# A change to a kernel

A Trainium2 kernel in Tile for eight cores. Each change is traced through the code before it is run; then its result is given, and at the end why.

## The inputs

From the reference program:

~~~python
kernel_name = 'mk_xattn_ffn_d1_seqx_r4_360664'
~~~

The reference program's inputs, by name, type and shape, before any split over the cores:

~~~text
x: bfloat16 [4, 512, 512]
ctx_1024: bfloat16 [4, 512, 256]
L0_xattn_Wq: bfloat16 [512, 512]
L0_xattn_bq: bfloat16 [512]
L0_xattn_Wk: bfloat16 [256, 512]
L0_xattn_bk: bfloat16 [512]
L0_xattn_Wv: bfloat16 [256, 512]
L0_xattn_bv: bfloat16 [512]
L0_xattn_Wkv_dca: bfloat16 [256, 1024]
L0_xattn_bkv_dca: bfloat16 [1024]
L0_xattn_qn_w: bfloat16 [32]
L0_xattn_qn_b: bfloat16 [32]
L0_xattn_kn_w: bfloat16 [32]
L0_xattn_kn_b: bfloat16 [32]
L0_xattn_kn_dca_w: bfloat16 [32]
L0_xattn_kn_dca_b: bfloat16 [32]
L0_xattn_Wo: bfloat16 [512, 512]
L0_xattn_bo: bfloat16 [512]
L0_ffn_Wr: bfloat16 [512, 7]
L0_ffn_br: bfloat16 [7]
L0_ffn_gate_bias: bfloat16 [7]
L0_ffn_Wup: bfloat16 [7, 512, 512]
L0_ffn_bup: bfloat16 [7, 512]
L0_ffn_Wgate: bfloat16 [7, 512, 512]
L0_ffn_bgate: bfloat16 [7, 512]
L0_ffn_Wdown: bfloat16 [7, 512, 512]
L0_ffn_bdown: bfloat16 [7, 512]
L0_ffn_Wsu: bfloat16 [512, 512]
L0_ffn_bsu: bfloat16 [512]
L0_ffn_Wsg: bfloat16 [512, 512]
L0_ffn_bsg: bfloat16 [512]
L0_ffn_Wsd: bfloat16 [512, 512]
L0_ffn_bsd: bfloat16 [512]
~~~

## The kernel

This version passes the check below.

~~~python
import contextlib
import numpy as np
import ml_dtypes
import concourse.bass as bass
from concourse.libnrt import PhysicalAddress, TRN2_NUM_CORES_PER_NODE, get_dma_mask_from_physical, logical_to_physical_core_id
import concourse.tile as tile
from concourse import mybir
BF = mybir.dt.bfloat16
F32 = mybir.dt.float32
AF = mybir.ActivationFunctionType
OP = mybir.AluOpType
AX = mybir.AxisListType
C_ID, C_CEN, C_B, C_EARLY, C_MASK, C_TRI, C_ONE, C_IOTA, C_END = 0, 128, 256, 260, 260, 262, 390, 518, 646
def input_shard_spec():
    return {
        "x": (("core_a", "core_b"), "hbm", None),
        "ctx_1024": (("core_a", "core_b"), None, None),
    }
def _consts():
    p = np.arange(128)
    t = np.zeros((128, C_END), np.float32)
    t[:, C_ID:C_ID + 128] = np.eye(128)
    same = (p[:, None] // 32) == (p[None, :] // 32)
    t[:, C_CEN:C_CEN + 128] = np.eye(128) - same / 32.0
    t[:, C_TRI:C_TRI + 128] = p[:, None] <= p[None, :]
    t[:, C_ONE:C_ONE + 128] = 1.0
    t[:, C_IOTA:C_IOTA + 128] = p[None, :] + 1
    for h in range(4):
        t[:, C_B + h] = (p // 32 == h) / 32.0
    t[:, C_MASK] = p < 112
    t[:, C_MASK + 1] = p >= 112
    return t.astype(ml_dtypes.bfloat16)
def kernel(tc, ins, outs):
    nc = tc.nc
    out = outs[0]
    cst_d = nc.inline_tensor(_consts(), name="cst_tab")
    W = {k: _ap(ins["L0_xattn_" + k]) for k in ("Wq", "bq", "Wk", "bk", "Wv", "bv", "Wkv_dca", "bkv_dca",
                                          "qn_w", "qn_b", "kn_w", "kn_dca_w", "Wo", "bo")}
    F = {k: _ap(ins["L0_ffn_" + k]) for k in ("Wr", "br", "gate_bias", "Wup", "bup", "Wgate", "bgate", "Wdown",
                                         "bdown", "Wsu", "bsu", "Wsg", "bsg", "Wsd", "bsd")}
    with (
        tc.sbuf_pool(name="wts", bufs=1) as wp,
        tc.sbuf_pool(name="acts", bufs=1) as ap,
        tc.sbuf_pool(name="work", bufs=3) as kp,
        tc.psum_pool(name="ps", bufs=1) as pp,
    ):
        pre = tc.sbuf_pool(name="pre", bufs=1)
        pq = pre.__enter__()
        def big(dt=F32):
            return pp.tile([128, 2, 512], dt, name="big", tag="big", bufs=2)
        def one(shape=(128, 512), dt=F32, tag="one"):
            return pp.tile(list(shape), dt, name="one", tag=tag, bufs=4 if tag == "one" else 2)
        ubuf = [ap.tile([128, 4, 128], BF, name=f"ub{i}") for i in range(2)]
        sbuf = [ap.tile([128, 4, 128], BF, name=f"sb{i}") for i in range(2)]
        wz = ap.tile([128, 512], BF, name="wz")
        nc.vector.memset(wz[:], 0.0)
        wps = one()
        for _ in range(10):
            nc.tensor.matmul(wps[:], wz[:, 0:128], wz[:], start=True, stop=True)
        x_sb = ap.tile([128, 2, 512], BF, name="x_sb")
        y_sb = pq.tile([128, 4, 256], BF, name="y_sb")
        cst = wp.tile([128, C_EARLY], BF, name="cst")
        cst2 = wp.tile([128, C_END - C_EARLY], BF, name="cst2")
        wkv = wp.tile([128, 2, 1024], BF, name="wkv")
        wd = wp.tile([128, 2, 1024], BF, name="wd")
        wq = wp.tile([128, 4, 512], BF, name="wq")
        wo = wp.tile([128, 4, 512], BF, name="wo")
        rows = wp.tile([12, 128], BF, name="rows")
        rows2 = wp.tile([12, 128], BF, name="rows2")
        frows = wp.tile([64, 128], BF, name="frows")
        bd = wp.tile([8, 512], BF, name="bd")
        bo_row = wp.tile([1, 512], BF, name="bo_row")
        wr = wp.tile([128, 4, 16], BF, name="wr")
        rbr = wp.tile([2, 16], BF, name="rbr")
        kt = lambda a: a.rearrange("(k p) d -> p k d", p=128)
        bk_v = W["bk"].rearrange("(g hh two d) -> two g hh d", g=2, hh=4, two=2)
        bv_v = W["bv"].rearrange("(g hh two d) -> two g hh d", g=2, hh=4, two=2)
        nc.vector.memset(wr[:], 0.0)
        nc.vector.memset(rbr[:], 0.0)
        nc.vector.memset(rbr[0:1, 15:16], -3.0e38)
        big_loads = []
        def load(eng, out_ap, in_ap, behind=3):
            d = eng.dma_start(out=out_ap, in_=in_ap)
            if len(big_loads) >= behind:
                dep(tc, d, big_loads[-behind], True)
            big_loads.append(d)
        load(nc.sync, x_sb[:], x_rows(ins["x"]), 9)
        load(nc.scalar, cst[:], cst_d[:, 0:C_EARLY], 9)
        load(nc.sync, y_sb[:], kt(ins["ctx_1024"][0]), 9)
        for i in range(2):
            nc.gpsimd.dma_start(out=rows[4 + 2 * i:6 + 2 * i, :].rearrange("g (hh d) -> g hh d", hh=4),
                                in_=(bk_v, bv_v)[i][0])
        nc.gpsimd.dma_start(out=rows[8:12, :], in_=W["bkv_dca"][0:512].rearrange("(g p) -> g p", p=128))
        nc.gpsimd.dma_start(out=rows[0:4, :], in_=W["bq"].rearrange("(g p) -> g p", p=128))
        load(nc.scalar, wkv[:, :, 0:512], kt(W["Wk"]), 9)
        load(nc.sync, wq[:, :, 0:256], kt(W["Wq"][:, 0:256]), 9)
        load(nc.scalar, wd[:, :, 0:512], kt(W["Wkv_dca"][:, 0:512]), 9)
        nc.scalar.preload_act_table_set("natural_log_exp_and_others")
        for i, b in ((8, "qn_b"), (9, "kn_w"), (10, "kn_dca_w"), (11, "qn_w")):
            nc.gpsimd.dma_start(out=rows2[i:i + 1, :].rearrange("a (r d) -> a r d", r=4),
                                in_=W[b].unsqueeze(0).unsqueeze(0).to_broadcast([1, 4, 32]))
        load(nc.sync, wkv[:, :, 512:1024], kt(W["Wv"]), 9)
        load(nc.sync, wd[:, :, 512:1024], kt(W["Wkv_dca"][:, 512:1024]), 5)
        load(nc.sync, wq[:, :, 256:512], kt(W["Wq"][:, 256:512]), 4)
        load(nc.sync, cst2[:], cst_d[:, C_EARLY:C_END], 4)
        load(nc.sync, wo[:], kt(W["Wo"]), 4)
        small = []
        def later(out_ap, in_ap):
            small.append((out_ap, in_ap))
        for i, v in enumerate((bk_v, bv_v)):
            later(rows2[2 * i:2 * i + 2, :].rearrange("g (hh d) -> g hh d", hh=4), v[1])
        later(rows2[4:8, :], W["bkv_dca"][512:1024].rearrange("(g p) -> g p", p=128))
        later(bo_row[:], W["bo"].unsqueeze(0))
        later(wr[:, :, 0:7], F["Wr"].rearrange("(k p) e -> p k e", p=128))
        for o, b in ((0, "br"), (8, "br")):
            later(rbr[0:1, o:o + 7], F[b].unsqueeze(0))
        later(rbr[1:2, 8:15], F["gate_bias"].unsqueeze(0))
        later(frows[0:28, :], F["bup"].rearrange("e (g p) -> (e g) p", p=128))
        later(frows[28:32, :], F["bsu"].rearrange("(g p) -> g p", p=128))
        later(frows[32:60, :], F["bgate"].rearrange("e (g p) -> (e g) p", p=128))
        later(frows[60:64, :], F["bsg"].rearrange("(g p) -> g p", p=128))
        later(bd[0:7, :], F["bdown"][:, :])
        later(bd[7:8, :], F["bsd"].unsqueeze(0))
        def smalls(n):
            for _ in range(n):
                if small:
                    o, i = small.pop(0)
                    nc.gpsimd.dma_start(out=o, in_=i)
        smalls(3)
        wall = [wp.tile([128, 8, 4, 512], BF, name=f"wall{j}") for j in range(3)]
        wu, wg, wdn = [[w[:, (e + 7) % 8] for e in range(8)] for w in wall]
        names = [("Wsu", "Wsg", "Wsd", 7)] + [("Wup", "Wgate", "Wdown", e) for e in range(7)]
        for cols in ((0, 1), (2,)):
            for nms in names:
                e = nms[3]
                for j in cols:
                    load(nc.sync, wall[j][:, e], kt(F[nms[j]] if e == 7 else F[nms[j]][e]))
                    smalls(2)
        ident = cst[:, C_ID:C_ID + 128]
        cen = cst[:, C_CEN:C_CEN + 128]
        tri = cst2[:, C_TRI - C_EARLY:C_TRI - C_EARLY + 128]
        ones = cst2[:, C_ONE - C_EARLY:C_ONE - C_EARLY + 128]
        iota = cst2[:, C_IOTA - C_EARLY:C_IOTA - C_EARLY + 128]
        cmask = cst2[:, C_MASK - C_EARLY:C_MASK - C_EARLY + 2]
        eps = wp.tile([128, 3], F32, name="eps")
        nc.vector.memset(eps[:, 0:1], 1e-5)
        nc.vector.memset(eps[:, 1:2], 1e-6)
        nc.vector.memset(eps[:, 2:3], -1.0)
        prob = ap.tile([128, 2, 8], F32, name="prob")
        pb = ap.tile([128, 2, 8], BF, name="pb")
        nc.vector.memset(prob[:], 1.0)
        nc.vector.memset(pb[:], 1.0)
        v012 = ap.tile([128, 3, 16, 33], BF, name="v012")
        v3 = ap.tile([128, 16, 2, 33], BF, name="v3")
        nc.vector.memset(v012[:, :, :, 32:33], 1.0)
        def ln_stats(src, eps_ap, out2):
            st = kp.tile([128, 6], F32, name="st")
            nc.vector.bn_stats(out=st[:], in_=src)
            nc.vector.bn_aggr(out=out2[:, 0:2], in_=st[:])
            nc.scalar.activation(out=out2[:, 2:3], in_=out2[:, 1:2], func=AF.Ln, bias=eps_ap)
            return nc.scalar.activation(out=out2[:, 3:4], in_=out2[:, 2:3], func=AF.Exp, scale=-0.5)
        yt = pq.tile([128, 2, 512], BF, name="yt")
        xnt = pq.tile([128, 4, 256], BF, name="xnt")
        s4s = []
        for t in range(2):
            s4 = kp.tile([128, 4], F32, name="s4")
            ln_done = ln_stats(x_sb[:, t, :], eps[:, 0:1], s4)
            s4s.append(s4)
        for k in range(2):
            ps = one((128, 512), BF)
            for t in range(4):
                nc.tensor.transpose(ps[:, t * 128:(t + 1) * 128], y_sb[:, t, k * 128:(k + 1) * 128], ident)
            (nc.vector.tensor_copy if k else nc.scalar.copy)(out=yt[:, k, :], in_=ps[:])
        for t in range(2):
            s4 = s4s[t]
            xn = kp.tile([128, 512], BF, name="xn")
            ap_ins = nc.vector.tensor_scalar(out=xn[:], in0=x_sb[:, t, :], scalar1=s4[:, 0:1], scalar2=s4[:, 3:4],
                                             op0=OP.subtract, op1=OP.mult)
            ps = one((128, 4, 128), BF)
            for k in range(4):
                nc.tensor.transpose(ps[:, k, :], xn[:, k * 128:(k + 1) * 128], ident)
            (nc.scalar.copy if t else nc.vector.tensor_copy)(out=xnt[:, :, t * 128:(t + 1) * 128], in_=ps[:])
        rt = wp.tile([128, 12], F32, name="rt")
        ps = one((128, 12), BF)
        nc.tensor.transpose(ps[:], rows[:], ident[0:12, 0:12])
        nc.vector.tensor_copy(out=rt[:], in_=ps[:])
        bk_m = [rt[:, 4 + g:5 + g] for g in range(4)]
        wkv_h = wkv[:].rearrange("p k (h two d) -> p k h two d", two=2, d=32)
        wk = pq.tile([128, 2, 512], BF, name="wk")
        with tc.issue_after(ln_done.ins):
            for half in range(2):
                (nc.vector.tensor_copy if half else nc.scalar.copy)(
                    out=wk[:, :, half * 256:(half + 1) * 256].rearrange("p k (h d) -> p k h d", d=32),
                    in_=wkv_h[:, :, half * 8:(half + 1) * 8, 0, :])
        raw = pq.tile([128, 4, 768], BF, name="raw")
        ckq = pq.tile([128, 4, 768], BF, name="ckq")
        sq = pq.tile([128, 4, 768], BF, name="sq")
        kT = ap.tile([128, 4, 512], BF, name="kT")
        qT = ap.tile([128, 4, 256], BF, name="qT")
        psr = {}
        def raw_k(g):
            psr["k", g] = ps = one()
            for k in range(2):
                nc.tensor.matmul(ps[:, 0:496], wk[:, k, g * 128:(g + 1) * 128], yt[:, k, 0:496], start=(k == 0),
                                 stop=(k == 1))
        def raw_k_out(g):
            nc.scalar.activation(out=raw[:, g, 0:496], in_=psr["k", g][:, 0:496], func=AF.Identity, bias=bk_m[g])
        def raw_q(g):
            psr["q", g] = ps = one((128, 256))
            for k in range(4):
                nc.tensor.matmul(ps[:], wq[:, k, g * 128:(g + 1) * 128], xnt[:, k, :], start=(k == 0), stop=(k == 3))
        def raw_q_out(g):
            nc.vector.tensor_scalar(out=raw[:, g, 512:768], in0=psr["q", g][:], scalar1=rt[:, g:g + 1], scalar2=None,
                                    op0=OP.add)
        def raw_dca():
            ps = one((128, 4, 16))
            for g in range(4):
                for k in range(2):
                    nc.tensor.matmul(ps[:, g, :], wd[:, k, g * 128:(g + 1) * 128], yt[:, k, 496:512],
                                     start=(k == 0), stop=(k == 1))
            nc.vector.tensor_tensor(out=raw[:, :, 496:512], in0=ps[:],
                                    in1=rt[:, 8:12].unsqueeze(2).to_broadcast([128, 4, 16]), op=OP.add)
        def two_parts(early):
            if early:
                b = big()
                return b, b[:, 0, :], b[:, 1, 0:256]
            return None, one()[:], one((128, 256))[:]
        def fill(dst, n):
            for _ in range(n):
                nc.tensor.matmul(dst, wz[:, 0:128], wz[:, 0:512], start=True, stop=True)
        def fill_on(dst, n):
            for _ in range(n):
                nc.tensor.matmul(dst, wz[:, 0:128], wz[:, 0:512], start=False, stop=False, skip_group_check=True)
        def center(g, early, n=0):
            psr["c", g] = b, pk, pv = two_parts(early)
            fill(pk, n)
            nc.tensor.matmul(pk, cen, raw[:, g, 0:512], start=True, stop=True)
            nc.tensor.matmul(pv, cen, raw[:, g, 512:768], start=True, stop=True)
        def center_out(g, eng):
            b, pk, pv = psr["c", g]
            copy = nc.scalar.copy if eng == "act" else nc.vector.tensor_copy
            if b is not None:
                copy(out=ckq[:, g, :], in_=b[:].rearrange("p a n -> p (a n)")[:, 0:768])
            else:
                copy(out=ckq[:, g, 0:512], in_=pk)
                copy(out=ckq[:, g, 512:768], in_=pv)
        def square(g, eng):
            eng.tensor_mul(out=sq[:, g, :], in0=ckq[:, g, :], in1=ckq[:, g, :])
        rstd = [pq.tile([128, 6, 128], BF, name=f"rstd{g}") for g in range(4)]
        last_spread = [None]
        def inv_std(g, early):
            st = one((128, 6, 4))
            for i in range(6):
                nc.tensor.matmul(st[:, i, :], sq[:, g, i * 128:(i + 1) * 128], cst[:, C_B:C_B + 4], start=True,
                                 stop=True)
            lnv = kp.tile([128, 6, 4], F32, name="lnv")
            nc.scalar.activation(out=lnv[:], in_=st[:], func=AF.Ln, bias=eps[:, 1:2])
            dst = rstd[g][:].rearrange("p i (h d) -> p (i h) d", h=4)
            if early:
                nc.scalar.activation(out=dst, in_=lnv[:].rearrange("p i h -> p (i h)").unsqueeze(2).to_broadcast(
                    [128, 24, 32]), func=AF.Exp, scale=-0.5)
                return
            r = kp.tile([128, 6, 4], BF, name="r")
            nc.scalar.activation(out=r[:], in_=lnv[:], func=AF.Exp, scale=-0.5)
            last_spread[0] = nc.gpsimd.tensor_copy(
                out=dst, in_=r[:].rearrange("p i h -> p (i h)").unsqueeze(2).to_broadcast([128, 24, 32]))
        rt2 = wp.tile([128, 12], F32, name="rt2")
        bvt = wp.tile([128, 4], F32, name="bvt")
        cmf = wp.tile([128, 2], F32, name="cmf")
        def vectors2():
            ps = one((128, 12), BF)
            nc.tensor.transpose(ps[:], rows2[:], ident[0:12, 0:12])
            nc.vector.tensor_copy(out=rt2[:], in_=ps[:])
            nc.gpsimd.tensor_add(out=bvt[:], in0=rt2[:, 0:4], in1=rt2[:, 4:8])
            nc.gpsimd.tensor_copy(out=wr[:, :, 8:15], in_=wr[:, :, 0:7])
            nc.gpsimd.tensor_copy(out=cmf[:], in_=cmask)
            nc.gpsimd.tensor_copy(out=v3[:, :, :, 32], in_=cmask.unsqueeze(1).to_broadcast([128, 16, 2]))
        def expand(g, early, n=0):
            psr["e", g] = _, pk, pv = two_parts(early)
            fill(pk, n)
            for i in (4, 5, 0, 1, 2, 3):
                dst = pk[:, i * 128:(i + 1) * 128] if i < 4 else pv[:, (i - 4) * 128:(i - 3) * 128]
                nc.tensor.matmul(dst, rstd[g][:, i, :], ident, start=True, stop=True)
        def normed(g):
            _, pk, pv = psr["e", g]
            nc.vector.scalar_tensor_tensor(out=qT[:, g, :], in0=pv, scalar=rt2[:, 11:12], in1=ckq[:, g, 512:768],
                                           op0=OP.mult, op1=OP.mult)
            nc.vector.tensor_scalar(out=qT[:, g, :], in0=qT[:, g, :], scalar1=rt2[:, 8:9], scalar2=None, op0=OP.add)
            for lo, hi, w in ((0, 496, 9), (496, 512, 10)):
                nc.vector.scalar_tensor_tensor(out=kT[:, g, lo:hi], in0=pk[:, lo:hi], scalar=rt2[:, w:w + 1],
                                               in1=ckq[:, g, lo:hi], op0=OP.mult, op1=OP.mult)
        def value(t, half, act):
            ps = one((128, 8, 32))
            hs = slice(8 * half, 8 * half + 8)
            for k in range(2):
                rhs = wkv_h[:, k, hs, 1, :] if t < 4 else wd[:, k, 512 + 256 * half:768 + 256 * half]
                nc.tensor.matmul(ps[:], yt[:, k, min(t, 3) * 128:min(t, 3) * 128 + 128], rhs, start=(k == 0),
                                 stop=(k == 1))
            if t < 3:
                (nc.scalar.copy if act else nc.vector.tensor_copy)(out=v012[:, t, hs, 0:32], in_=ps[:])
            elif act:
                nc.scalar.mul(out=v3[:, hs, t - 3, 0:32], in_=ps[:], mul=cmf[:, t - 3:t - 2])
            else:
                nc.vector.tensor_scalar(out=v3[:, hs, t - 3, 0:32], in0=ps[:], scalar1=cmf[:, t - 3:t - 2],
                                        scalar2=None, op0=OP.mult)
        x1 = ap.tile([128, 2, 512], F32, name="x1")
        xn2 = ap.tile([128, 2, 512], BF, name="xn2")
        xt2 = ap.tile([128, 4, 256], BF, name="xt2")
        mask = ap.tile([128, 2, 8], BF, name="mask")
        probT = ap.tile([8, 256], BF, name="probT")
        posm = ap.tile([128, 2, 8], F32, name="posm")
        cnt = ap.tile([128, 8], mybir.dt.int32, name="cnt")
        lall = ap.tile([128, 2, 4, 8], F32, name="lall")
        ctxt = ap.tile([128, 2, 4, 128], BF, name="ctxt")
        pos, tms, pas = {}, {}, {}
        def scores(t, g, pr):
            s = big()
            pt = kp.tile([128, 2, 512], BF, name="pt")
            for kt in range(4):
                for j in range(2):
                    b = 32 * (2 * pr + j)
                    nc.tensor.matmul(s[:, j, kt * 128:(kt + 1) * 128], kT[b:b + 32, g, kt * 128:(kt + 1) * 128],
                                     qT[b:b + 32, g, t * 128:(t + 1) * 128], start=True, stop=True)
            nc.scalar.activation(out=pt[:], in_=s[:], func=AF.Exp, scale=float(32 ** -0.5))
            return pt
        def weigh(t, g, pr, pt):
            if pr == 0:
                pos[t, g] = one()
            po = pos[t, g]
            for j in range(2):
                hh = 2 * pr + j
                h = 4 * g + hh
                nc.tensor.matmul(po[:, 66 * hh:66 * hh + 66], pt[:, j, 384:512], v3[:, h].rearrange("p m d -> p (m d)"), start=True, stop=False)
                for kt in range(3):
                    nc.tensor.matmul(po[:, 66 * hh:66 * hh + 33], pt[:, j, kt * 128:(kt + 1) * 128],
                                     v012[:, kt, h, :], start=False, stop=(kt == 2))
            if pr == 0:
                return
            pov = po[:, 0:264].rearrange("p (h m d) -> p h m d", h=4, m=2)
            rl = kp.tile([128, 4, 2], F32, name="rl")
            nc.vector.reciprocal(out=rl[:].unsqueeze(3), in_=pov[:, :, :, 32:33])
            tm = kp.tile([128, 2, 4, 32], BF, name="tm")
            nc.vector.tensor_tensor(out=tm[:].rearrange("p m h d -> p h m d"), in0=pov[:, :, :, 0:32],
                                    in1=rl[:].unsqueeze(3).to_broadcast([128, 4, 2, 32]), op=OP.mult)
            nc.vector.tensor_copy(out=lall[:, t, g, :].rearrange("p (h m) -> p h m", m=2).unsqueeze(3),
                                  in_=pov[:, :, :, 32:33])
            tms[t, g] = tm
        def residual(t):
            pas[t] = one()
            nc.tensor.matmul(pas[t][:], ident, x_sb[:, t, :], start=True, stop=False)
            nc.tensor.matmul(pas[t][:], ones[0:1, :], bo_row[:], start=False, stop=False)
        def context(t, g):
            po = pos[t, g]
            for m in range(2):
                nc.tensor.matmul(po[:, 264:392], tms[t, g][:, m].rearrange("p h d -> p (h d)"), ident,
                                 start=(m == 0), stop=(m == 1))
            nc.vector.tensor_scalar(out=ctxt[:, t, g, :], in0=po[:, 264:392], scalar1=bvt[:, g:g + 1], scalar2=None,
                                    op0=OP.add)
        def project(t, g):
            nc.tensor.matmul(pas[t][:], ctxt[:, t, g, :], wo[:, g, :], start=False, stop=(g == 3))
        s4n = {}
        def norm2_stats(t):
            s4n[t] = s4 = kp.tile([128, 5], F32, name="s5")
            ln_stats(pas[t][:], eps[:, 0:1], s4)
        def norm2_out(t, both):
            pa, s4 = pas[t], s4n[t]
            for half in range(1 if both else 2):
                hs = slice(half * 256, (half + 1) * 256)
                nc.vector.tensor_scalar(out=xn2[:, t, hs], in0=pa[:, hs], scalar1=s4[:, 0:1],
                                        scalar2=s4[:, 3:4], op0=OP.subtract, op1=OP.mult)
            if both:
                nm = kp.tile([128, 2], F32, name="nm")
                nc.vector.tensor_scalar(out=nm[:, 0:1], in0=s4[:, 0:1], scalar1=-1.0, scalar2=None, op0=OP.mult)
                nc.scalar.mul(out=nm[:, 1:2], in_=nm[:, 0:1], mul=s4[:, 3:4])
                nc.scalar.activation(out=xn2[:, t, 256:512], in_=pa[:, 256:512], func=AF.Identity, bias=nm[:, 1:2],
                                     scale=s4[:, 3:4])
        def norm2(t):
            norm2_stats(t)
            norm2_out(t, t == 1)
        def keep(t):
            (nc.scalar.copy if t else nc.vector.tensor_copy)(out=x1[:, t, :], in_=pas[t][:])
        def norm2_t(t, tag="one"):
            ps = one((128, 4, 128), BF, tag)
            for k in range(4):
                nc.tensor.transpose(ps[:, k, :], xn2[:, t, k * 128:(k + 1) * 128], ident)
            nc.vector.tensor_copy(out=xt2[:, :, t * 128:(t + 1) * 128], in_=ps[:])
        lok = ap.tile([128, 1], BF, name="lok")
        def in_range():
            for b in ubuf + sbuf:
                with tc.issue_after(last_spread[0].ins):
                    nc.gpsimd.memset(b[:], 0.0)
            lr = lall[:].rearrange("p t g h -> p (t g h)")
            ge = kp.tile([128, 64], F32, name="ge")
            le = kp.tile([128, 64], F32, name="le")
            nc.gpsimd.tensor_scalar(out=ge[:], in0=lr, scalar1=1e-15, scalar2=None, op0=OP.is_ge)
            nc.gpsimd.tensor_scalar(out=le[:], in0=lr, scalar1=1e15, scalar2=None, op0=OP.is_le)
            nc.gpsimd.tensor_mul(out=ge[:], in0=ge[:], in1=le[:])
            nc.vector.tensor_reduce(out=lok[:], in_=ge[:], axis=AX.X, op=OP.min)
        rt_ps, rt_gt = {}, {}
        def logits(t, tag="one"):
            pgc = one((128, 40), F32, tag)
            pg = pgc[:, 0:16]
            rt_ps[t] = pgc[:, 16:40].rearrange("p (a e) -> p a e", a=3)
            nc.tensor.matmul(pg, ones[0:2, :], rbr[:], start=True, stop=False)
            for k in range(4):
                nc.tensor.matmul(pg, xt2[:, k, t * 128:(t + 1) * 128], wr[:, k, :], start=False, stop=(k == 3))
            gt = kp.tile([128, 16], F32, name="gt")
            m8 = kp.tile([128, 8], F32, name="m8")
            nc.vector.tensor_copy(out=gt[:], in_=pg)
            nc.vector.max(out=m8[:], in_=gt[:, 8:16])
            nc.vector.tensor_scalar(out=mask[:, t, :], in0=gt[:, 8:16], scalar1=m8[:, 1:2], scalar2=None, op0=OP.is_ge)
            rt_gt[t] = gt, m8
        def selected(t):
            gt, m8 = rt_gt[t]
            mk = kp.tile([128, 8], F32, name="mk")
            zz = kp.tile([128, 8], F32, name="zz")
            sm = kp.tile([128, 3], F32, name="sm")
            nc.vector.tensor_scalar(out=mk[:], in0=gt[:, 8:16], scalar1=m8[:, 1:2], scalar2=1.0, op0=OP.is_ge,
                                    op1=OP.subtract)
            nc.vector.scalar_tensor_tensor(out=zz[:], in0=mk[:], scalar=1e30, in1=gt[:, 0:8], op0=OP.mult, op1=OP.add)
            nc.vector.reduce_max(out=sm[:, 2:3], in_=zz[:], axis=AX.X, negate=True)
            ex = nc.scalar.activation(out=zz[:], in_=zz[:], func=AF.Exp, bias=sm[:, 2:3], accum_out=sm[:, 0:1])
            rt_gt[t] = zz, sm
            return ex
        def shares(t):
            zz, sm = rt_gt[t]
            nc.gpsimd.tensor_tensor(out=sm[:, 1:2], in0=sm[:, 0:1], in1=eps[:, 2:3], op=OP.pow)
            nc.gpsimd.tensor_scalar(out=prob[:, t, 0:7], in0=zz[:, 0:7], scalar1=sm[:, 1:2], scalar2=None, op0=OP.mult)
            nc.gpsimd.tensor_copy(out=pb[:, t, 0:7], in_=prob[:, t, 0:7])
        def counts(t):
            pcs = rt_ps[t]
            if t == 0:
                nc.tensor.matmul(pcs[:, 0, :], tri, mask[:, 0, :], start=True, stop=True)
            else:
                nc.tensor.matmul(pcs[:, 2, 7:8], ones, lok[:], start=True, stop=True)
                nc.tensor.matmul(pcs[:, 2, 0:7], ones, mask[:, 0, 0:7], start=True, stop=False)
                nc.tensor.matmul(pcs[:, 2, 0:7], ones, mask[:, 1, 0:7], start=False, stop=True)
                nc.tensor.matmul(pcs[:, 1, :], ones, mask[:, 0, :], start=True, stop=False)
                nc.tensor.matmul(pcs[:, 1, :], tri, mask[:, 1, :], start=False, stop=True)
                nc.vector.tensor_scalar(out=cnt[:, 0:7], in0=pcs[:, 2, 0:7], scalar1=1.0, scalar2=128.0, op0=OP.max,
                                        op1=OP.min)
                okc = kp.tile([128, 1], F32, name="okc")
                nc.vector.reduce_max(out=okc[:], in_=pcs[:, 2, 0:7], axis=AX.X)
                last_cnt[0] = nc.vector.scalar_tensor_tensor(out=cnt[:, 7:8], in0=okc[:], scalar=128.0,
                                                             in1=pcs[:, 2, 7:8], op0=OP.is_le, op1=OP.mult)
            nc.vector.tensor_tensor(out=posm[:, t, :], in0=pcs[:, t, :], in1=mask[:, t, :], op=OP.mult)
        def router(t):
            logits(t)
            counts(t)
            ex = selected(t)
            shares(t)
            return ex
        def router_t(t):
            ps = one((8, 128), BF)
            nc.tensor.transpose(ps[:], pb[:, t, :], ident)
            nc.vector.tensor_copy(out=probT[:, t * 128:(t + 1) * 128], in_=ps[:])
        us = ap.tile([128, 2, 4, 128], BF, name="us")
        gs = ap.tile([128, 4, 256], BF, name="gs")
        last_cnt = [None]
        pus = {}
        def up0(t, lo=0, hi=4):
            if lo == 0:
                pus[t] = one((128, 4, 128))
            for i in range(lo, hi):
                for k in range(4):
                    nc.tensor.matmul(pus[t][:, i, :], wu[0][:, k, i * 128:(i + 1) * 128],
                                     xt2[:, k, t * 128:(t + 1) * 128], start=(k == 0), stop=(k == 3))
        def up0_out(t, lo=0, hi=4):
            for i in range(lo, hi):
                nc.scalar.activation(out=us[:, t, i, :], in_=pus[t][:, i, :], func=AF.Identity,
                                     bias=frt[:, 28 + i:29 + i])
        phs = {}
        def gate0(t):
            phs[t] = one((128, 4, 128))
            for i in range(4):
                for k in range(4):
                    nc.tensor.matmul(phs[t][:, i, :], wg[0][:, k, i * 128:(i + 1) * 128], us[:, t, k, :],
                                     start=(k == 0), stop=(k == 3))
        def gate0_out(t):
            sl = kp.tile([128, 4, 128], BF, name="sl0")
            for i in range(4):
                nc.scalar.activation(out=sl[:, i, :], in_=phs[t][:, i, :], func=AF.Silu, bias=frt[:, 60 + i:61 + i])
            return nc.gpsimd.tensor_mul(out=gs[:, :, t * 128:(t + 1) * 128], in0=sl[:], in1=us[:, t])
        frt = wp.tile([128, 64], F32, name="frt")
        def biases():
            ps = one((128, 64), BF)
            nc.tensor.transpose(ps[:], frows[:], ident[0:64, 0:64])
            nc.vector.tensor_copy(out=frt[:], in_=ps[:])
        groups = [(0, 0), (1, 0), (0, 1), (0, 2), (0, 3), (1, 1), (1, 2), (1, 3)]
        chunks = [(t, g, pr) for t, g in groups for pr in range(2)]
        todo = {i: [] for i in range(16)}
        pts = {}
        def at(i, f, *a):
            todo[i].append(lambda: f(*a))
        at(0, expand, 2, False, 3)
        at(0, normed, 2)
        at(0, inv_std, 3, False)
        at(1, value, 0, 1, False)
        at(1, value, 1, 1, False)
        at(2, expand, 3, False, 1)
        at(2, normed, 3)
        at(2, value, 2, 1, False)
        at(3, value, 3, 1, False)
        at(3, value, 4, 1, False)
        at(6, biases)
        for m, (t, g) in enumerate(groups[:-1]):
            at(2 * m + 2, context, t, g)
        at(8, residual, 0)
        for g in range(3):
            at(9, project, 0, g)
        at(10, project, 0, 3)
        at(11, norm2_stats, 0)
        at(12, norm2_out, 0, False)
        at(12, residual, 1)
        at(12, project, 1, 0)
        at(13, project, 1, 1)
        at(13, keep, 0)
        at(14, norm2_t, 0, "big")
        at(15, project, 1, 2)
        at(15, logits, 0, "big")
        with tc.manual_schedule(engines={mybir.EngineType.PE, mybir.EngineType.Activation, mybir.EngineType.DVE}):
            raw_k(0)
            raw_k_out(0)
            raw_q(0)
            raw_q_out(0)
            raw_dca()
            raw_k(1)
            raw_k_out(1)
            raw_q(1)
            raw_q_out(1)
            value(0, 0, True)
            center(0, True)
            center_out(0, "act")
            center(1, True)
            square(0, nc.vector)
            center_out(1, "act")
            value(1, 0, True)
            raw_k(2)
            raw_q(2)
            inv_std(0, True)
            square(1, nc.vector)
            vectors2()
            raw_q_out(2)
            raw_k_out(2)
            value(2, 0, True)
            expand(0, True, 2)
            inv_std(1, True)
            normed(0)
            center(2, False)
            center_out(2, "act")
            expand(1, False, 3)
            pts[0] = scores(*chunks[0])
            normed(1)
            raw_k(3)
            raw_q(3)
            pts[1] = scores(*chunks[1])
            raw_k_out(3)
            raw_q_out(3)
            square(2, nc.vector)
            value(3, 0, True)
            value(4, 0, True)
            inv_std(2, False)
            center(3, False, 3)
            center_out(3, "act")
            square(3, nc.vector)
            for i, p in enumerate(chunks):
                if i + 2 < 16:
                    pts[i + 2] = scores(*chunks[i + 2])
                weigh(*p, pts.pop(i))
                for f in todo[i]:
                    f()
            fill_on(pas[1][:], 1)
            context(1, 3)
            fill_on(pas[1][:], 1)
            project(1, 3)
            norm2(1)
            up0(0)
            up0_out(0)
            selected(0)
            counts(0)
            shares(0)
            fill(one()[:], 8)
            norm2_t(1)
            fill(one()[:], 2)
            keep(1)
            in_range()
            logits(1)
            up0(1, 0, 3)
            up0_out(1, 0, 2)
            last_exp = selected(1)
            counts(1)
            up0(1, 3, 4)
            up0_out(1, 2, 4)
            shares(1)
            gate0(0)
            router_t(0)
        _, ns = nc.values_load_multi_w_load_instructions(
            cnt[0:1, 0:8], [mybir.EngineType.PE, mybir.EngineType.Activation, mybir.EngineType.DVE,
                            mybir.EngineType.Pool, mybir.EngineType.SP], min_val=0,
            max_val=128, skip_runtime_bounds_check_because="clamped to 1..128, or to 0..128, when it is written")
        *ns, fast = ns
        regs_of = {}
        for eng, name in ((nc.tensor, "pe"), (nc.vector, "dve"), (nc.scalar, "act")):
            regs = [eng.shape_register(i) for i in range(7)]
            shapes = [[(1, n)] for n in ns]
            if name == "act":
                regs += [eng.shape_register(7 + i) for i in range(7)]
                shapes += [[(1, n), (128, 4)] for n in ns]
            for i in range(0, len(regs), 4):
                eng.move_shape(regs[i:i + 4], shapes[i:i + 4])
            regs_of[name] = regs
        def sized(name, e, f, aps, kw):
            r = regs_of[name][e - 1]
            return f(**{k: a.shape_from_register(r) for k, a in aps.items()}, **kw)
        def exact_attention(xp):
            parts = ((0, 496), (496, 512))
            tm = xp.tile([128, 2, 512], BF, name="xtm")
            with tc.For_i(0, 32) as i:
                t, h = i // 16, i % 16
                g, hh = h // 4, h % 4
                vh = [v012[:, kt, bass.ds(h, 1), 0:32] for kt in range(3)]
                vh += [v3[:, bass.ds(h, 1), m, 0:32] for m in range(2)]
                qm = xp.tile([128, 128], BF, name="xqm")
                nc.vector.tensor_tensor(
                    out=qm[:].unsqueeze(1), in0=qT[:, bass.ds(g, 1), bass.ds(t * 128, 128)],
                    in1=cst[:, bass.ds(hh + C_B, 1)].unsqueeze(2).to_broadcast([128, 1, 128]), op=OP.mult)
                s = one()
                nc.tensor.matmul(s[:], qm[:], kT[:, bass.ds(g, 1), :], start=True, stop=True)
                mx = xp.tile([128, 2], F32, name="xmx")
                nl = xp.tile([128, 2], F32, name="xnl")
                p = xp.tile([128, 512], BF, name="xp")
                sc = 32 * float(32 ** -0.5)
                for j, (lo, hi) in enumerate(parts):
                    nc.vector.reduce_max(out=mx[:, j:j + 1], in_=s[:, lo:hi], axis=AX.X)
                nc.vector.tensor_scalar(out=mx[:], in0=mx[:], scalar1=-sc, scalar2=None, op0=OP.mult)
                for j, (lo, hi) in enumerate(parts):
                    nc.scalar.activation(out=p[:, lo:hi], in_=s[:, lo:hi], func=AF.Exp, scale=sc,
                                         bias=mx[:, j:j + 1], accum_out=nl[:, j:j + 1])
                nc.vector.reciprocal(out=nl[:], in_=nl[:])
                for j, (lo, hi) in enumerate(parts):
                    nc.vector.tensor_scalar(out=p[:, lo:hi], in0=p[:, lo:hi], scalar1=nl[:, j:j + 1], scalar2=None,
                                            op0=OP.mult)
                ps = one((128, 4, 128), BF)
                for kt in range(4):
                    nc.tensor.transpose(ps[:, kt, :], p[:, kt * 128:(kt + 1) * 128], ident)
                pT = xp.tile([128, 4, 128], BF, name="xpT")
                nc.vector.tensor_copy(out=pT[:], in_=ps[:])
                po = one((128, 32))
                for j, v in enumerate(vh):
                    nc.tensor.matmul(po[:], pT[:, min(j, 3), :], v, start=(j == 0), stop=(j == 4))
                nc.vector.tensor_copy(out=tm[:].rearrange("p t d -> p (t d)")[:, bass.ds(i * 32, 32)], in_=po[:])
            for t in range(2):
                pc = one((128, 4, 128))
                for g in range(4):
                    nc.tensor.matmul(pc[:, g, :], tm[:, t, g * 128:(g + 1) * 128], ident, start=True, stop=True)
                nc.vector.tensor_tensor(out=ctxt[:, t], in0=pc[:],
                                        in1=bvt[:].unsqueeze(2).to_broadcast([128, 4, 128]), op=OP.add)
                residual(t)
                for g in range(4):
                    project(t, g)
        def exact_ffn(xp):
            for t in range(2):
                acc = one()
                nc.tensor.matmul(acc[:], probT[:, t * 128:(t + 1) * 128], bd[:], start=True, stop=True)
                nc.vector.tensor_tensor(out=x1[:, t, :], in0=acc[:], in1=x1[:, t, :], op=OP.add)
            with tc.For_i(0, 8) as e:
                u = xp.tile([128, 4, 256], BF, name="xu")
                h = xp.tile([128, 4, 256], F32, name="xh")
                s = xp.tile([128, 4, 256], BF, name="xs")
                for w, src, dst, col in ((wall[0], xt2, u, 0), (wall[1], u, h, 32)):
                    ph = big()
                    pv = ph[:].rearrange("p a (b n) -> p (a b) n", b=2)
                    for i in range(4):
                        for k in range(4):
                            nc.tensor.matmul(pv[:, i, :], w[:, bass.ds(e, 1), k, i * 128:(i + 1) * 128], src[:, k, :],
                                             start=(k == 0), stop=(k == 3))
                    nc.vector.tensor_tensor(out=dst[:], in0=pv, in1=frt[:, bass.ds(col + 4 * e, 4)].unsqueeze(
                        2).to_broadcast([128, 4, 256]), op=OP.add)
                nc.scalar.activation(out=s[:], in_=h[:], func=AF.Silu)
                nc.vector.tensor_mul(out=s[:], in0=s[:], in1=u[:])
                for t in range(2):
                    acc = one()
                    for k in range(4):
                        nc.tensor.matmul(acc[:], s[:, k, t * 128:(t + 1) * 128], wall[2][:, bass.ds(e, 1), k, :],
                                         start=(k == 0), stop=(k == 3))
                    nc.vector.scalar_tensor_tensor(out=x1[:, t, :], in0=acc[:], scalar=prob[:, t, bass.ds(e, 1)],
                                                   in1=x1[:, t, :], op0=OP.mult, op1=OP.add)
            for a in (posm, prob, pb, probT, us, gs):
                nc.vector.memset(a[:], 0.0)
        pre.__exit__(None, None, None)
        with tc.If(fast < 128, name="exact"):
            with tc.sbuf_pool(name="exact", bufs=1) as xp:
                exact_attention(xp)
                for t in range(2):
                    norm2(t)
                    keep(t)
                    norm2_t(t)
                for t in range(2):
                    last_exp = router(t)
                    router_t(t)
                exact_ffn(xp)
        junk = wp.tile([1, 1], F32, name="junk")
        to_silu = nc.scalar.activation(out=junk[:], in_=posm[0:1, 0, 0:1], func=AF.Silu)
        ffn = tc.sbuf_pool(name="ffn", bufs=2, reuse_waits="tile")
        fp = ffn.__enter__()
        selTs, gTs, sels = {}, {}, {}
        xbuf = [fp.tile([128, 4, 128], BF, name=f"xb{i}", bufs=1) for i in range(2)]
        pss = fp.tile([128, 8], F32, name="pss", bufs=1)
        def gather(e):
            sel = fp.tile([128, 2, 128], BF, name=f"sel{e}", bufs=1)
            for t in range(2):
                nc.vector.tensor_scalar(out=sel[:, t, :], in0=iota, scalar1=posm[:, t, e - 1:e], scalar2=None,
                                        op0=OP.is_equal)
            px = one((128, 4, 128))
            for k in range(4):
                for t in range(2):
                    sized("pe", e, nc.tensor.matmul, dict(out=px[:, k, :], rhs=sel[:, t, :]),
                          dict(lhsT=xn2[:, t, k * 128:(k + 1) * 128], start=(t == 0), stop=(t == 1)))
            r = regs_of["act"][6 + e]
            with tc.issue_after(to_silu.ins):
                nc.scalar.activation(out=xbuf[e % 2][:].shape_from_register(r), in_=px[:].shape_from_register(r),
                                     func=AF.Copy)
            sels[e] = sel
        def back(e):
            sel = sels[e]
            px = big()
            for t in range(2):
                nc.tensor.matmul(px[:, 0, t * 128:(t + 1) * 128], sel[:, t, :], ident, start=True, stop=True)
            for t in range(2):
                nc.tensor.matmul(px[:, 0, 256:257], sel[:, t, :], pb[:, t, e - 1:e], start=(t == 0), stop=(t == 1))
            selT = fp.tile([128, 2, 128], BF, name=f"selT{e}", bufs=1)
            nc.scalar.copy(out=selT[:].rearrange("p t n -> p (t n)"), in_=px[:, 0, 0:256])
            nc.vector.tensor_copy(out=pss[:, e:e + 1], in_=px[:, 0, 256:257])
            selTs[e] = selT
        def up(e):
            col = 4 * (e - 1)
            pu = one((128, 4, 128))
            for i in range(4):
                for k in range(4):
                    sized("pe", e, nc.tensor.matmul, dict(out=pu[:, i, :], rhs=xbuf[e % 2][:, k, :]),
                          dict(lhsT=wu[e][:, k, i * 128:(i + 1) * 128], start=(k == 0), stop=(k == 3)))
            for i in range(4):
                sized("dve", e, nc.vector.tensor_scalar, dict(out=ubuf[e % 2][:, i, :], in0=pu[:, i, :]),
                      dict(scalar1=frt[:, col + i:col + i + 1], scalar2=None, op0=OP.add))
        def gate(e):
            col = 32 + 4 * (e - 1)
            ph = one((128, 4, 128))
            for i in range(4):
                for k in range(4):
                    sized("pe", e, nc.tensor.matmul, dict(out=ph[:, i, :], rhs=ubuf[e % 2][:, k, :]),
                          dict(lhsT=wg[e][:, k, i * 128:(i + 1) * 128], start=(k == 0), stop=(k == 3)))
            if True:
                for i in range(4):
                    sized("act", e, nc.scalar.activation, dict(out=sbuf[e % 2][:, i, :], in_=ph[:, i, :]),
                          dict(func=AF.Silu, bias=frt[:, col + i:col + i + 1]))
            gT = fp.tile([128, 4, 128], BF, name=f"gT{e}", bufs=1)
            nc.vector.tensor_mul(out=gT[:], in0=sbuf[e % 2][:], in1=ubuf[e % 2][:])
            gTs[e] = gT
        gate0(1)
        gather(1)
        gate0_out(0)
        gather(2)
        up(1)
        last_gs = gate0_out(1)
        router_t(1)
        for e in range(1, 8):
            if e + 2 < 8:
                gather(e + 2)
            if e + 1 < 8:
                up(e + 1)
            gate(e)
            back(e)
        shapes = [[128, 2, 256], [128, 1, 256], [128, 1, 256]]
        mine = [ap.tile(s, BF, name=f"mine{i}") for i, s in enumerate(shapes)]
        every = [fp.tile([128, 7, s[1] * 256], BF, name=f"every{i}", bufs=1) for i, s in enumerate(shapes)]
        for ev in every:
            with tc.issue_after(last_gs.ins):
                nc.gpsimd.memset(ev[:], 0.0)
        def base(acc, t, c, first):
            cs = slice(c * 256, (c + 1) * 256)
            ts = slice(t * 128, (t + 1) * 128)
            nc.tensor.matmul(acc, probT[:, ts], bd[:, cs], start=first, stop=False, skip_group_check=True)
            for k in range(4):
                nc.tensor.matmul(acc, gs[:, k, ts], wdn[0][:, k, cs], start=False, stop=False, skip_group_check=True)
        def down(e0, c):
            es = [e for e in (e0, e0 + 1) if e < 8]
            pe = big()
            for i, e in enumerate(es):
                for k in range(4):
                    nc.tensor.matmul(pe[:, 0, i * 256:(i + 1) * 256], gTs[e][:, k, :],
                                     wdn[e][:, k, c * 256:(c + 1) * 256], start=(k == 0), stop=(k == 3))
            eo = fp.tile([128, 512], BF, name="eo", bufs=4)
            for i, e in enumerate(es):
                dst, src = eo[:, i * 256:(i + 1) * 256], pe[:, 0, i * 256:(i + 1) * 256]
                if i == 0:
                    nc.scalar.mul(out=dst, in_=src, mul=pss[:, e:e + 1])
                else:
                    nc.vector.tensor_scalar(out=dst, in0=src, scalar1=pss[:, e:e + 1], scalar2=None, op0=OP.mult)
            return [(e, eo[:, i * 256:(i + 1) * 256]) for i, e in enumerate(es)]
        def scatter(acc, t, eos):
            for e, eo in eos:
                nc.tensor.matmul(acc, selTs[e][:, t, :], eo, start=False, stop=(e == 7), skip_group_check=True)
        acc = one((128, 2, 256))
        for t in range(2):
            base(acc[:, t, :], t, 0, t == 0)
        prev = None
        for e0 in (1, 3, 5, 7):
            cur = down(e0, 0)
            if prev:
                for t in range(2):
                    scatter(acc[:, t, :], t, prev)
            prev = cur
        accs = [one((128, 256)) for _ in range(2)]
        base(accs[0][:], 0, 1, True)
        for t in range(2):
            scatter(acc[:, t, :], t, prev)
        nc.vector.tensor_tensor(out=mine[0][:], in0=acc[:], in1=x1[:, :, 0:256], op=OP.add)
        base(accs[1][:], 1, 1, True)
        eos = []
        for e0 in (1, 3, 5, 7):
            eos += down(e0, 1)
        for t in range(2):
            scatter(accs[t][:], t, eos)
            nc.vector.tensor_tensor(out=mine[1 + t][:, 0, :], in0=accs[t][:], in1=x1[:, t, 256:512], op=OP.add)
        with tc.collective(replica_groups=[list(range(8))], shared_outs=[e[:] for e in every], sems=3) as cc:
            for arm in tc.SwitchCoreId([mybir.EngineType.Pool]):
                rank, root, masks = routes(arm)
                if not rank:
                    cc.wait_entry_barrier(synchronizes=[])
                for i in range(3):
                    if rank:
                        cc.remote_dma(every[i][:, rank - 1, :], mine[i][:].rearrange("p t d -> p (t d)"),
                                      remote_sem=cc.sems[i], pid=root, routing_id=arm.pa.rid,
                                      dma_engine_mask=masks[rank])
                    else:
                        cc.wait_inc(cc.sems[i], sum(bin(m).count("1") for m in masks[1:]), acquire=[every[i][:]])
        orow = out.rearrange("b (hb t p) d -> p (b hb) t d", hb=2, t=2)
        for i, (ts, cs) in enumerate(((slice(0, 2), slice(0, 256)), (slice(0, 1), slice(256, 512)),
                                      (slice(1, 2), slice(256, 512)))):
            nc.scalar.dma_start(out=orow[:, 0, ts, cs], in_=mine[i][:])
            nc.sync.dma_start(out=orow[:, 1:8, ts, cs], in_=every[i][:].rearrange("p r (t d) -> p r t d", d=256))
        ffn.__exit__(None, None, None)
def routes(arm):
    phys = [logical_to_physical_core_id(lg, arm.node_id_4, trn_type="TRN2") for lg in range(TRN2_NUM_CORES_PER_NODE)]
    first = arm.logical - arm.logical % 8
    masks = [get_dma_mask_from_physical(phys[first + r], phys[first]) for r in range(8)]
    return arm.logical % 8, PhysicalAddress.from_phys(phys[first]).pnc, masks
def dep(tc, later, earlier, sync):
    tc.add_manual_dep(later.ins, earlier.ins.name,
                      mybir.DependencyInfo(mybir.DependencyClass.Sync if sync else mybir.DependencyClass.NoSync,
                                           mybir.DependencyReason.DATA), reason="order")
def x_rows(x):
    return x[0].rearrange("(t p) d -> p t d", p=128)
def _ap(h):
    return h[tuple(slice(None) for _ in h.shape)]
~~~

## The check

Each version is built for the chip and then run in the instruction-level simulator with its race detector on. The run must end, and the outputs must be finite and agree with the reference within bounds. A version can fail by a data race, a semaphore race, a deadlock, NaN or inf, wrong values, a read of memory that it has not written, or a refusal by the build. The simulator fills memory that was never written with NaN and refuses most reads of bytes that still belong to an earlier tile. Tile gives a tile its slot at its first write; tiles of one tag take their slots in the order in which the code first writes them, while other ready work may be reordered; a deadlock over slots is found when the kernel is built.

## Change 1, to the kernel above

~~~diff
--- before.py
+++ after.py
@@ -364,13 +364,14 @@
             ln_stats(pas[t][:], eps[:, 0:1], s4)
         def norm2_out(t, both):
             pa, s4 = pas[t], s4n[t]
+            if both:
+                nm = kp.tile([128, 2], F32, name="nm")
+                nc.vector.tensor_scalar(out=nm[:, 0:1], in0=s4[:, 0:1], scalar1=-1.0, scalar2=None, op0=OP.mult)
             for half in range(1 if both else 2):
                 hs = slice(half * 256, (half + 1) * 256)
                 nc.vector.tensor_scalar(out=xn2[:, t, hs], in0=pa[:, hs], scalar1=s4[:, 0:1],
                                         scalar2=s4[:, 3:4], op0=OP.subtract, op1=OP.mult)
             if both:
-                nm = kp.tile([128, 2], F32, name="nm")
-                nc.vector.tensor_scalar(out=nm[:, 0:1], in0=s4[:, 0:1], scalar1=-1.0, scalar2=None, op0=OP.mult)
                 nc.scalar.mul(out=nm[:, 1:2], in_=nm[:, 0:1], mul=s4[:, 3:4])
                 nc.scalar.activation(out=xn2[:, t, 256:512], in_=pa[:, 256:512], func=AF.Identity, bias=nm[:, 1:2],
                                      scale=s4[:, 3:4])
@@ -471,7 +472,7 @@
                                      bias=frt[:, 28 + i:29 + i])
         phs = {}
         def gate0(t):
-            phs[t] = one((128, 4, 128))
+            phs[t] = one((128, 4, 128), F32, "one" if t else "big")
             for i in range(4):
                 for k in range(4):
                     nc.tensor.matmul(phs[t][:, i, :], wg[0][:, k, i * 128:(i + 1) * 128], us[:, t, k, :],
@@ -479,6 +480,7 @@
         def gate0_out(t):
             sl = kp.tile([128, 4, 128], BF, name="sl0")
             for i in range(4):
+              with tc.issue_after(to_silu.ins):
                 nc.scalar.activation(out=sl[:, i, :], in_=phs[t][:, i, :], func=AF.Silu, bias=frt[:, 60 + i:61 + i])
             return nc.gpsimd.tensor_mul(out=gs[:, :, t * 128:(t + 1) * 128], in0=sl[:], in1=us[:, t])
         frt = wp.tile([128, 64], F32, name="frt")
@@ -593,7 +595,6 @@
             up0_out(1, 2, 4)
             shares(1)
             gate0(0)
-            router_t(0)
         _, ns = nc.values_load_multi_w_load_instructions(
             cnt[0:1, 0:8], [mybir.EngineType.PE, mybir.EngineType.Activation, mybir.EngineType.DVE,
                             mybir.EngineType.Pool, mybir.EngineType.SP], min_val=0,
@@ -668,14 +669,15 @@
                 h = xp.tile([128, 4, 256], F32, name="xh")
                 s = xp.tile([128, 4, 256], BF, name="xs")
                 for w, src, dst, col in ((wall[0], xt2, u, 0), (wall[1], u, h, 32)):
-                    ph = big()
-                    pv = ph[:].rearrange("p a (b n) -> p (a b) n", b=2)
+                    pv = [one((128, 2, 256)) for _ in range(2)]
                     for i in range(4):
                         for k in range(4):
-                            nc.tensor.matmul(pv[:, i, :], w[:, bass.ds(e, 1), k, i * 128:(i + 1) * 128], src[:, k, :],
+                            nc.tensor.matmul(pv[i // 2][:, i % 2, :], w[:, bass.ds(e, 1), k, i * 128:(i + 1) * 128], src[:, k, :],
                                              start=(k == 0), stop=(k == 3))
-                    nc.vector.tensor_tensor(out=dst[:], in0=pv, in1=frt[:, bass.ds(col + 4 * e, 4)].unsqueeze(
-                        2).to_broadcast([128, 4, 256]), op=OP.add)
+                    for a in range(2):
+                        nc.vector.tensor_tensor(out=dst[:, 2 * a:2 * a + 2, :], in0=pv[a][:],
+                                                in1=frt[:, bass.ds(col + 4 * e + 2 * a, 2)].unsqueeze(
+                                                    2).to_broadcast([128, 2, 256]), op=OP.add)
                 nc.scalar.activation(out=s[:], in_=h[:], func=AF.Silu)
                 nc.vector.tensor_mul(out=s[:], in0=s[:], in1=u[:])
                 for t in range(2):
@@ -762,6 +764,7 @@
         gather(2)
         up(1)
         last_gs = gate0_out(1)
+        router_t(0)
         router_t(1)
         for e in range(1, 8):
             if e + 2 < 8:
~~~

### Trace

1. The diff, hunk by hunk.
   - `norm2_out`: the `nm` tile and its negation on VectorE move ahead of the `xn2` write (pool `kp`, 3 slots).
   - `gate0`: `phs[0]` goes from PSUM tag "one" to tag "big"; `phs[1]` keeps "one".
   - `gate0_out`: each Silu is placed under `tc.issue_after(to_silu.ins)`.
   - Prologue: `router_t(0)` leaves the manual schedule.
   - `exact_ffn`: one `big()` of two banks becomes two "one" tiles of `[128, 2, 256]`, with the matmul indices and bias adds split to match.
   - After `gate0_out(1)`: `router_t(0)` is added ahead of `router_t(1)`.

2. `nm`. `nm[:, 0:1]` is written from `s4[:, 0:1]`, which `bn_aggr` in `ln_stats` writes, and `norm2_stats(t)` runs first at both `norm2` calls. Could the ScalarE read of `nm[:, 0:1]` come too soon? Its writer now stands earlier on VectorE, and Tile orders the two engines by the tile. `nm[:, 1:2]` is still written by `nc.scalar.mul` before the activation takes it as bias. The pair sits under `if both`, so t=0 never reads `nm`.

3. PSUM space for `phs[0]`. `one(..., F32, "big")` selects `bufs=4 if tag == "one" else 2`, so 2 slots, as `big()` declares. The tile is 4*128*4 = 2048 bytes, one bank in a slot of two. Tags: 4 one-bank slots plus 2 two-bank slots are 8 banks, unchanged. Each region `phs[0][:, i, :]` finishes its k=0..3 group before the next i starts, so the `first_mm` of the next i clears bits only of finished sums.

4. Can `gate0(0)` get a "big" slot inside the manual schedule? The last first writes of that tag are scores 14 (in trip 12), scores 15 (in trip 13), `norm2_t(0, "big")` in trip 14, `logits(0, "big")` in trip 15, then `phs[0]`. `norm2_t(0)` takes the slot of scores 14, whose Exp was issued with those scores. `logits(0)` takes that of scores 15. `phs[0]` needs the slot of `norm2_t(0)`, whose only reader is the VectorE copy into `xt2`, far earlier in the VectorE order. The other slot holds `rt_ps[0]`, last read by the `posm` product of `counts(0)`, also earlier. PE does not wait on anything issued after it.

5. `phs[0]` is held across the `If`. Does the exact arm need two "big" slots? `exact_attention` uses `one`; `norm2_t(t)` and `router(t)` use the default tag; `exact_ffn` no longer calls `big()`. After the `If`, the first "big" is in `back(1)`, which has the second slot free, and `gate0_out(0)` is traced before it, so the first slot is released as well.

6. `exact_ffn` indices. i=0: `pv[0][:, 0, :]`; i=1: `pv[0][:, 1, :]`; i=2: `pv[1][:, 0, :]`; i=3: `pv[1][:, 1, :]`. Each tile is 2*256*4 = 2048 bytes, one bank, and each output is 256 columns. The start at i=1, k=0 clears the bits of the bank while the i=0 sum is already complete; its data stay.
   Bias adds: a=0 covers `dst[:, 0:2, :]` with `frt` columns col+4e and the next; a=1 covers `dst[:, 2:4, :]` with col+4e+2 and the next. For e=7, col=32, a=1 this is columns 62 and 63 of 64. Shapes are `[128, 2, 256]` on all three operands, with one PSUM input, which VectorE may take.

7. Slots of "one" in that loop. Per trip: pv0, pv1 (up), pv0, pv1 (gate), acc t=0, acc t=1: six first writes over four slots. With all four free, acc 0 waits for the first up tile, released by its VectorE add, which precedes `h` and `s`; acc 1 takes the second likewise. The gate tiles and the accumulators are released likewise; their readers are VectorE adds of the same trip. Is another "one" tile live through this loop? `phs[0]` no longer is; `pas` ends at `keep(t)`; `rt_ps` ends at the `posm` product in `counts`. No cycle appears.

8. `probT`. Who writes columns 0:128 before each read? In the ordinary path the first read is `base(acc[:, 0, :], 0, 0, True)`, traced after the new `router_t(0)`. In the exact path, `router_t(t)` inside the arm writes both halves before `exact_ffn` reads them. So the removed early write had no reader of its own.
   Could the late write undo the zeroing? The arm does `memset(a[:], 0.0)` on `pb` in full, column 7 included, so `router_t(0)` transposes zeros and `probT` stays zero for t=0, as it does for t=1. In the ordinary path `pb[:, 0, 0:7]` comes from `shares(0)` and column 7 from the initial memset to 1.0.

9. The order after the `If` on "one": `phs[1]`, px of gather 1, px of gather 2, pu of up 1, then the transpose of `router_t(0)`, then that of `router_t(1)`. The first four fill four slots. `router_t(0)` needs one of them released, such as `phs[1]`, by the four Silu reads of `gate0_out(1)`; these need `phs[1]`, `frt` and `to_silu`, none behind `router_t(0)`. `router_t(1)` needs another, such as px 1, read by the ScalarE copy into `xbuf[1]`. In the trips, `gather(3)` needs one more, such as px 2, likewise freed by ScalarE. At e=7 neither gather nor up runs.

10. `issue_after(to_silu.ins)` in `gate0_out`. Is the name bound at the call? `to_silu` is assigned after the `If`, before both calls, and the function looks it up in the enclosing scope at call time. The edge runs from each ScalarE Silu to an earlier ScalarE instruction that depends only on `posm`. `posm` is finished by `counts` or the arm's memset, neither of which waits on `gate0_out`. The `with` is indented two spaces within the `for`, its body two further, which parses. The Pool multiply stays outside it and its result is still returned for `last_gs`.

11. Exact-path value of the shared expert: `us` is zeroed in the arm, so `gate0_out(0)` multiplies the old `phs[0]` by zero into `gs`. `phs[0]` still holds finite sums, since no tile in the arm takes a "big" slot.

12. Weighing. No read precedes its write, no slot wait closes a circle, and no operand leaves the rules of its engine. The riskiest new access is the late write of `probT[:, 0:128]` after the arm has zeroed it; the full memset of `pb` closes it, and `base` comes later in the code. Next is `phs[0]` held in "big" across the branch, closed by the arm no longer using that tag. The expectation is that the version passes.

Verdict before the run: it passes the check (chance of passing: 88 in 100).

### Result

The version passed the check.

## Why change 1 passed

A near version deadlocked:

~~~text
concourse.bass_interp.DeadlockException: Deadlock detected!
Tile one_1157 (needed by I-1138, BassTileConditionalBlock from kernel.py::692) is waiting for a slot of tag 'one' (without tag= or offset=, a tile's tag is its name) of pool 'ps' (bufs=4); only 1 of that tag's slots is held (by one_1062), but this control-flow block can't start until as many are free as its body uses.
If the tiles on a line above must be live at the same time, raise bufs= for their tag or give some of them another tag.
Core 0, ins I-1382, InstActivation from kernel.py::704 deadlocked waiting for instruction I-1255, InstTensorTensor from kernel.py::447 to complete in instruction I-1382
[cut]
~~~

From that version to this one:

~~~diff
--- before.py
+++ after.py
@@ -473,5 +473,5 @@
         phs = {}
         def gate0(t):
-            phs[t] = one((128, 4, 128))
+            phs[t] = one((128, 4, 128), F32, "one" if t else "big")
             for i in range(4):
                 for k in range(4):
@@ -670,12 +670,13 @@
                 s = xp.tile([128, 4, 256], BF, name="xs")
                 for w, src, dst, col in ((wall[0], xt2, u, 0), (wall[1], u, h, 32)):
-                    ph = big()
-                    pv = ph[:].rearrange("p a (b n) -> p (a b) n", b=2)
+                    pv = [one((128, 2, 256)) for _ in range(2)]
                     for i in range(4):
                         for k in range(4):
-                            nc.tensor.matmul(pv[:, i, :], w[:, bass.ds(e, 1), k, i * 128:(i + 1) * 128], src[:, k, :],
+                            nc.tensor.matmul(pv[i // 2][:, i % 2, :], w[:, bass.ds(e, 1), k, i * 128:(i + 1) * 128], src[:, k, :],
                                              start=(k == 0), stop=(k == 3))
-                    nc.vector.tensor_tensor(out=dst[:], in0=pv, in1=frt[:, bass.ds(col + 4 * e, 4)].unsqueeze(
-                        2).to_broadcast([128, 4, 256]), op=OP.add)
+                    for a in range(2):
+                        nc.vector.tensor_tensor(out=dst[:, 2 * a:2 * a + 2, :], in0=pv[a][:],
+                                                in1=frt[:, bass.ds(col + 4 * e + 2 * a, 2)].unsqueeze(
+                                                    2).to_broadcast([128, 2, 256]), op=OP.add)
                 nc.scalar.activation(out=s[:], in_=h[:], func=AF.Silu)
                 nc.vector.tensor_mul(out=s[:], in0=s[:], in1=u[:])
~~~

The weak place is `phs[0]`, written before the `If` and read after it. Each Silu in `gate0_out` stands under `tc.issue_after(to_silu.ins)`, and `to_silu` reads `posm`, which the arm zeroes. So the release of `phs[0]` comes after the `If`.

The deciding rule comes from the message: a control-flow block cannot start until as many slots of a tag are free as its body uses. In the near version `phs[0]` was `one((128, 4, 128))`. The message finds one "one" slot held, by one_1062, which is `phs[0]`, the one tile of that tag written before the block and read after it, and the block waiting for one_1157. Counted from the hunk headers, line 704 is `to_silu` and line 447 is the `posm` product in `counts`, so the activation I-1382 waits for I-1255, the arm's own product, which cannot run before the block starts. That closes a cycle.

Here `one((128, 4, 128), F32, "one" if t else "big")` takes the held tile out of "one". The second difference replaces `ph = big()` in `exact_ffn` by two `one((128, 2, 256))` tiles, so the body uses no "big" slot and entry does not wait for that tag. The first edit with the old `big()` kept is not run.

The kernel before the change also held `phs[0]` in "one", but its Silus had no such edge, so Tile could likely place them before the block.

On a chip. No chip run of this version is shown, and a pass in the simulator leaves that open.

The trace in hindsight. The forecast was right. Step 5 decided it: the arm uses no "big" slot, so `phs[0]` may stay held across the `If`; step 7 notes that "`phs[0]` no longer is" in "one". The rule that slots are needed at block entry, which the message states, is not in the trace: step 7 tested slots trip by trip only. Step 12 ranked the `probT` write above the held tile, while the near version's run shows the held tile to be the real danger. The pass settles for the checker the order on "one" and `probT` in the ordinary path; the split bias adds, and the `probT` write after the arm has zeroed it, only if the run entered the arm. Step 8 is loose where it says that the removed write "had no reader of its own": before the change `base` read it whenever the arm did not run, and the new `router_t(0)` now serves that read. Step 11 claims too much: its reason shows that the arm leaves the bytes of `phs[0]` alone, not that they are finite, since an arm entered because a softmax sum left its range finds sums made from the attention it replaces.

To carry over. When a tile written before a Tile `If` is not used in its body and is read only by instructions pinned after it, check that the slots left in its tag cover the tiles of that tag that the block's body first writes, since the block cannot start until enough of them are free.
